# Early expert-weight prefetch in the MoE phase: the ring of w1 buffers goes from four to eight by borrowing `w1d`

A Trainium2 kernel in raw Bass, reviewed for correctness before it was run.

## The reference

~~~python
import numpy as np
import jax
import jax.numpy as jnp
def _softmax(x, axis=-1):
    return jax.nn.softmax(x, axis=axis)
def _gelu(x):
    return jax.nn.gelu(x, approximate=True)
def _silu(x):
    return jax.nn.silu(x)
def _sigmoid(x):
    return jax.nn.sigmoid(x)
def _layernorm(x, axis=-1, eps=1e-05):
    m = jnp.mean(x, axis=axis, keepdims=True)
    v = jnp.var(x, axis=axis, keepdims=True)
    return (x - m) / jnp.sqrt(v + eps)
def _scatter_add(tgt, idx, src, axis=0):
    return tgt.at[idx].add(src)
def _segment_sum(src, seg, n):
    return jax.ops.segment_sum(src, seg, n)
kernel_name = 'mk_seq_postln_d1_jaxref_r8_03d467'
def setup_inputs(seed: int=0):
    np.random.seed(seed)
    _w = jnp.asarray
    def _L0_attn_setup():
        import jax, jax.numpy as jnp
        import numpy as np
        D_MODEL = 128
        D_INNER = 128
        N_HEADS = 16
        HEAD_DIM = D_INNER // N_HEADS
        D_STATE = 16
        DT_RANK = 16
        CHUNK = 64
        PROJ = 2 * D_INNER + 2 * D_STATE * N_HEADS + DT_RANK
        def _forward(x, W_in, dt_W, dt_b, A_log, D_param, W_out, norm_w):
            B, S, _ = x.shape
            H, P, N, K = (N_HEADS, HEAD_DIM, D_STATE, CHUNK)
            proj = x @ W_in.T
            xp = proj[..., :D_INNER]
            z = proj[..., D_INNER:2 * D_INNER]
            o = 2 * D_INNER
            B_ssm = proj[..., o:o + N * H].reshape(B, S, H, N)
            C_ssm = proj[..., o + N * H:o + 2 * N * H].reshape(B, S, H, N)
            dt_low = proj[..., o + 2 * N * H:]
            dt = jax.nn.softplus(dt_low @ dt_W.T + dt_b)
            xp = xp.reshape(B, S, H, P)
            A = -jnp.exp(A_log)
            nC = S // K
            xc = xp.reshape(B, nC, K, H, P)
            dtc = dt.reshape(B, nC, K, H)
            Bc = B_ssm.reshape(B, nC, K, H, N)
            Cc = C_ssm.reshape(B, nC, K, H, N)
            dA = dtc * A
            dAcs = jnp.cumsum(dA, axis=2)
            Lm = jnp.exp(dAcs[:, :, :, None, :] - dAcs[:, :, None, :, :])
            causal = jnp.tril(jnp.ones((K, K), jnp.float32))
            Lm = Lm * causal[None, None, :, :, None]
            scores = jnp.einsum('bcihn,bcjhn->bcijh', Cc, Bc) * Lm * dtc[:, :, None, :, :]
            y_intra = jnp.einsum('bcijh,bcjhp->bcihp', scores, xc)
            decay_to_end = jnp.exp(dAcs[:, :, -1:, :] - dAcs)
            wx = (dtc * decay_to_end)[..., None] * xc
            chunk_state = jnp.einsum('bckhn,bckhp->bchnp', Bc, wx)
            chunk_decay = jnp.exp(dAcs[:, :, -1, :])
            def step(h, inp):
                d, s = inp
                return (d[:, :, None, None] * h + s, h)
            h0 = jnp.zeros((B, H, N, P), jnp.float32)
            _, h_states = jax.lax.scan(step, h0, (jnp.moveaxis(chunk_decay, 1, 0), jnp.moveaxis(chunk_state, 1, 0)))
            h_states = jnp.moveaxis(h_states, 0, 1)
            y_cross = jnp.einsum('bcthn,bchnp,bcth->bcthp', Cc, h_states, jnp.exp(dAcs))
            y = (y_intra + y_cross).reshape(B, S, H, P)
            y = y + xp * D_param[None, None, :, None]
            y = y.reshape(B, S, D_INNER)
            rms = jnp.sqrt(jnp.mean(y * y, axis=-1, keepdims=True) + 1e-06)
            y = y / rms * norm_w
            y = y * jax.nn.silu(z)
            return y @ W_out.T
        key = jax.random.key(seed)
        ks = jax.random.split(key, 6)
        B, S = (4, 512)
        x = jax.random.normal(ks[0], (B, S, D_MODEL), jnp.float32)
        W_in = jax.random.normal(ks[1], (PROJ, D_MODEL), jnp.float32) * 0.02
        dt_W = jax.random.normal(ks[2], (N_HEADS, DT_RANK), jnp.float32) * 0.1
        dt_b = jax.random.normal(ks[3], (N_HEADS,), jnp.float32) * 0.1
        A_log = jnp.full((N_HEADS,), jnp.log(0.5), jnp.float32)
        D_param = jnp.ones((N_HEADS,), jnp.float32)
        W_out = jax.random.normal(ks[4], (D_MODEL, D_INNER), jnp.float32) * 0.02
        norm_w = jnp.ones((D_INNER,), jnp.float32)
        return dict(x=x, W_in=W_in, dt_W=dt_W, dt_b=dt_b, A_log=A_log, D_param=D_param, W_out=W_out, norm_w=norm_w)
    _L0_attn_in = _L0_attn_setup()
    def _L0_ffn_setup():
        import jax, jax.numpy as jnp
        import numpy as np
        B, L, D = (4, 64, 128)
        E, TOP_K = (16, 4)
        F = 4 * D
        key = jax.random.key(seed)
        ks = jax.random.split(key, 6)
        scale = 0.02
        return {'x': jax.random.normal(ks[0], (B, L, D), jnp.float32), 'keys': jax.random.normal(ks[1], (E, D), jnp.float32), 'w1': jax.random.normal(ks[2], (E, F, D), jnp.float32) * scale, 'b1': jnp.zeros((E, F), jnp.float32), 'w2': jax.random.normal(ks[3], (E, D, F), jnp.float32) * scale, 'b2': jnp.zeros((E, D), jnp.float32), 'rw': jax.random.normal(ks[4], (E, D), jnp.float32) * scale, 'rb': jnp.zeros((E,), jnp.float32)}
    _L0_ffn_in = _L0_ffn_setup()
    _d = {'L0_attn_x': _L0_attn_in['x'], 'L0_attn_W_in': _L0_attn_in['W_in'], 'L0_attn_dt_W': _L0_attn_in['dt_W'], 'L0_attn_dt_b': _L0_attn_in['dt_b'], 'L0_attn_A_log': _L0_attn_in['A_log'], 'L0_attn_D_param': _L0_attn_in['D_param'], 'L0_attn_W_out': _L0_attn_in['W_out'], 'L0_attn_norm_w': _L0_attn_in['norm_w'], 'L0_ffn_keys': _L0_ffn_in['keys'], 'L0_ffn_w1': _L0_ffn_in['w1'], 'L0_ffn_b1': _L0_ffn_in['b1'], 'L0_ffn_w2': _L0_ffn_in['w2'], 'L0_ffn_b2': _L0_ffn_in['b2'], 'L0_ffn_rw': _L0_ffn_in['rw'], 'L0_ffn_rb': _L0_ffn_in['rb']}
    _x0 = _d['L0_attn_x']
    _d['L0_attn_x'] = jax.random.normal(jax.random.fold_in(jax.random.key(seed), 1), (1, 2048, 128), dtype=_x0.dtype)
    del _x0
    return _d
def reference(L0_attn_x, L0_attn_W_in, L0_attn_dt_W, L0_attn_dt_b, L0_attn_A_log, L0_attn_D_param, L0_attn_W_out, L0_attn_norm_w, L0_ffn_keys, L0_ffn_w1, L0_ffn_b1, L0_ffn_w2, L0_ffn_b2, L0_ffn_rw, L0_ffn_rb):
    def _L0_attn_ref(x, W_in, dt_W, dt_b, A_log, D_param, W_out, norm_w):
        import jax, jax.numpy as jnp
        import numpy as np
        D_MODEL = 128
        D_INNER = 128
        N_HEADS = 16
        HEAD_DIM = D_INNER // N_HEADS
        D_STATE = 16
        DT_RANK = 16
        CHUNK = 64
        PROJ = 2 * D_INNER + 2 * D_STATE * N_HEADS + DT_RANK
        def _forward(x, W_in, dt_W, dt_b, A_log, D_param, W_out, norm_w):
            B, S, _ = x.shape
            H, P, N, K = (N_HEADS, HEAD_DIM, D_STATE, CHUNK)
            proj = x @ W_in.T
            xp = proj[..., :D_INNER]
            z = proj[..., D_INNER:2 * D_INNER]
            o = 2 * D_INNER
            B_ssm = proj[..., o:o + N * H].reshape(B, S, H, N)
            C_ssm = proj[..., o + N * H:o + 2 * N * H].reshape(B, S, H, N)
            dt_low = proj[..., o + 2 * N * H:]
            dt = jax.nn.softplus(dt_low @ dt_W.T + dt_b)
            xp = xp.reshape(B, S, H, P)
            A = -jnp.exp(A_log)
            nC = S // K
            xc = xp.reshape(B, nC, K, H, P)
            dtc = dt.reshape(B, nC, K, H)
            Bc = B_ssm.reshape(B, nC, K, H, N)
            Cc = C_ssm.reshape(B, nC, K, H, N)
            dA = dtc * A
            dAcs = jnp.cumsum(dA, axis=2)
            Lm = jnp.exp(dAcs[:, :, :, None, :] - dAcs[:, :, None, :, :])
            causal = jnp.tril(jnp.ones((K, K), jnp.float32))
            Lm = Lm * causal[None, None, :, :, None]
            scores = jnp.einsum('bcihn,bcjhn->bcijh', Cc, Bc) * Lm * dtc[:, :, None, :, :]
            y_intra = jnp.einsum('bcijh,bcjhp->bcihp', scores, xc)
            decay_to_end = jnp.exp(dAcs[:, :, -1:, :] - dAcs)
            wx = (dtc * decay_to_end)[..., None] * xc
            chunk_state = jnp.einsum('bckhn,bckhp->bchnp', Bc, wx)
            chunk_decay = jnp.exp(dAcs[:, :, -1, :])
            def step(h, inp):
                d, s = inp
                return (d[:, :, None, None] * h + s, h)
            h0 = jnp.zeros((B, H, N, P), jnp.float32)
            _, h_states = jax.lax.scan(step, h0, (jnp.moveaxis(chunk_decay, 1, 0), jnp.moveaxis(chunk_state, 1, 0)))
            h_states = jnp.moveaxis(h_states, 0, 1)
            y_cross = jnp.einsum('bcthn,bchnp,bcth->bcthp', Cc, h_states, jnp.exp(dAcs))
            y = (y_intra + y_cross).reshape(B, S, H, P)
            y = y + xp * D_param[None, None, :, None]
            y = y.reshape(B, S, D_INNER)
            rms = jnp.sqrt(jnp.mean(y * y, axis=-1, keepdims=True) + 1e-06)
            y = y / rms * norm_w
            y = y * jax.nn.silu(z)
            return y @ W_out.T
        return _forward(x, W_in, dt_W, dt_b, A_log, D_param, W_out, norm_w)
    def _L0_ffn_ref(x, keys, w1, b1, w2, b2, rw, rb):
        import jax, jax.numpy as jnp
        import numpy as np
        B, L, D = (4, 64, 128)
        E, TOP_K = (16, 4)
        F = 4 * D
        diff = x[:, :, None, :] - keys
        dist2 = jnp.sum(diff * diff, axis=-1)
        logits = -dist2 + jnp.einsum('bld,ed->ble', x, rw) + rb
        topv, topi = jax.lax.top_k(logits, TOP_K)
        w = jax.nn.softmax(topv, axis=-1)
        hidden = jax.nn.gelu(jnp.einsum('bld,efd->blef', x, w1) + b1, approximate=False)
        exp_out = jnp.einsum('blef,edf->bled', hidden, w2) + b2
        sel = jnp.take_along_axis(exp_out, topi[..., None], axis=2)
        fused = jnp.sum(w[..., None] * sel, axis=2)
        return fused
    x = L0_attn_x
    x = _layernorm(x + _L0_attn_ref(x, L0_attn_W_in, L0_attn_dt_W, L0_attn_dt_b, L0_attn_A_log, L0_attn_D_param, L0_attn_W_out, L0_attn_norm_w), axis=-1)
    x = _layernorm(x + _L0_ffn_ref(x, L0_ffn_keys, L0_ffn_w1, L0_ffn_b1, L0_ffn_w2, L0_ffn_b2, L0_ffn_rw, L0_ffn_rb), axis=-1)
    return x
_drawn_inputs = setup_inputs
def setup_inputs(seed=0):
    import zlib
    import numpy as np
    out = dict(_drawn_inputs(seed))
    spreads = {'L0_attn_A_log': (-0.6931471824645996, 0.6),
     'L0_attn_D_param': (1.0, 0.6),
     'L0_attn_norm_w': (1.0, 0.6),
     'L0_ffn_b1': (0.0, 0.336),
     'L0_ffn_b2': (0.0, 0.1),
     'L0_ffn_rb': (0.0, 0.8)}
    factors = {'L0_attn_dt_W': 8.0, 'L0_attn_dt_b': 8.0, 'L0_ffn_rw': 8.0}
    for name, (base, spread) in spreads.items():
        noise = np.random.default_rng([zlib.crc32(name.encode()), seed]).standard_normal(out[name].shape)
        drawn = base * np.exp(spread * noise) if base else spread * noise
        out[name] = jnp.asarray(drawn.astype(out[name].dtype))
    for name, factor in factors.items():
        out[name] = (out[name] * factor).astype(out[name].dtype)
    return out
~~~

## The kernel before

This version passed the check below.

Parts that the change does not touch are left out, as marked.

~~~python
from contextlib import ExitStack
import numpy as np
import concourse.bass as bass
from concourse import mybir
ALU = mybir.AluOpType
ACT = mybir.ActivationFunctionType
AX_X = mybir.AxisListType.X
F32 = mybir.dt.float32
BF16 = mybir.dt.bfloat16
I32 = mybir.dt.int32
U32 = mybir.dt.uint32
P = 128
D = 128
S = 2048
NT = S // P
H, HD, NS = 16, 8, 16
Q = 64
NC = P // Q
HH = H // 2
HQ = H // 4
E, TOPK, F = 16, 4, 512
FB = F // P
NP = NT // 2
NA, NB = 4, 10
NF, NM = S * TOPK // P, E // 2
NBLK = NF + NM
EARLY = 5
NE = (EARLY * 2 * P * TOPK - E * (P - 1)) // P + 1
NBF = NF - NE
NBP = NF + 2 * NM
HB = P // 2
WB = F + FB + D
GT = 2
NG = NT // GT
ROW = D + 3 * TOPK
RA, RI, RG = D, D + TOPK, D + 2 * TOPK
SKIP = float(4 * S * TOPK)
EPS_LN, EPS_RMS = 1e-5, 1e-6
class Step:
    def __init__(self, base, unroll, off, peeled):
        self.base, self.unroll, self.off, self.peeled = base, unroll, off, peeled
    def back(self, k):
        return Step(self.base, self.unroll, self.off - k, self.peeled)
    def val(self, mul=1, add=0):
        fixed = self.off * mul + add
        return fixed if self.peeled else self.base * (self.unroll * mul) + fixed
    def count(self):
        return self.val(1, 1)
    def slot(self, ring):
        return self.off % ring
    def dma(self, ring):
        turn = self.off // ring
        return 16 * (turn + 1) if self.peeled else self.base * (16 * (self.unroll // ring)) + 16 * (turn + 1)
    def mixed(self):
        return self.peeled and self.off >= NF
    def entry(self, h):
        return NF + 2 * (self.off - NF) + h
    def rows_got(self, ring):
        early = 16 * ((NE - 1 - self.off % ring) // ring + 1)
        if self.peeled and self.off < NE:
            return 2 * self.dma(ring)
        if not self.mixed():
            return self.dma(ring) + early
        return 16 * (NF // ring) + early + 32 * ((self.off - NF) // ring + 1)
    def live(self, n):
        return not self.peeled or 0 <= self.off < n
    def had(self, k):
        return not self.peeled or self.off >= k
def run_steps(eng, body, n, unroll, lo, last, top=None, first=0):
    hi = lo + (n - lo) // unroll * unroll
    for s in range(first, lo):
        if top and s % unroll == 0:
            top(Step(0, unroll, s, True))
        body(Step(0, unroll, s, True))
# ... lines 75 to 79 left out
    for s in range(hi, last):
        if top and s % unroll == 0:
            top(Step(0, unroll, s, True))
        body(Step(0, unroll, s, True))
def wait_apart(eng, waits, past, past_value):
    waits = [(sem, v if isinstance(v, int) else eng.to_reg(v)) for sem, v in waits]
    eng.wait_ge(past, past_value)
    for sem, v in waits:
        eng.wait_ge(sem, v)
def const_table():
# ... lines 90 to 93 left out
    cols["eids"] = np.tile(np.arange(E), (P, TOPK)) * 1.0
    cols["ebase"] = np.tile(np.arange(E) * S, (P, 1)) * 1.0
    cols["tokid"] = (np.arange(NT)[None] * P + p)[:, :, None] * TOPK + np.arange(TOPK)[None, None] * 1.0
    cols["tokid"] = cols["tokid"].reshape(P, NT * TOPK)
    half = (p >= NF) * 1.0
    place = p - NE - NBF * half
    cols["part"] = p * 1.0
    cols["part_rows"] = p * float(P)
# ... lines 102 to 115 left out
SMALL = {"dt_b": (0, 16), "A_log": (16, 32), "D_param": (32, 48), "rb": (48, 64), "norm_w": (64, 65), "eps": (65, 67),
# ... lines 117 to 128 left out
def block_and_moe(nc, d, debug=None):
    at, _ = const_table()
    with ExitStack() as ctx:
        def sb(name, shape, dt=F32):
            return ctx.enter_context(nc.sbuf_tensor(name, shape, dt))
        def sem(name):
            return ctx.enter_context(nc.semaphore(name))
# ... lines 136 to 151 left out
        kb = sb("kb", [P, E])
        w1s = sb("w1s", [D, E, WB])
        w2s = sb("w2s", [P, E, FB, D])
        zrow = sb("zrow", [P, ROW])
        shared = sb("shared", [P, 8960])
# ... lines 157 to 199 left out
        pos = two("pos", [P, NC, E])
        slf, sli = two("slf", [P, NC, TOPK]), sb("sli", [P, NT, TOPK], I32)
        nbf, cum = sb("nbf", [P, 2, E]), sb("cum", [P, E])
        cnti, nbi = sb("cnti", [P, E], I32), sb("nbi", [P, 2, E], I32)
        fulls, cumu, cumx = sb("fulls", [P, E + 1]), sb("cumu", [P, E]), sb("cumx", [P, E])
        own = sb("own", [P, 2, E])
        ae, aneg = sb("ae", [P, E]), sb("aneg", [P, E])
        cmp_, cnb, eeq, cnn = sb("cmp_", [P, E]), sb("cnb", [P, E]), sb("eeq", [P, E]), sb("cnn", [P, 2, E])
        ev, ib, nbg = sb("ev", [P, 1]), sb("ib", [P, 1]), sb("nbg", [P, 2])
        em, pm = sb("em", [P, NM]), sb("pm", [P, NM])
        ecl, lo_, t1, t2 = (sb(n, [P, 1]) for n in ("ecl", "lo_", "t1", "t2"))
        stt_ = sb("stt_", [P, 1])
        dg = sb("dg", [P, 4, NBP])
        tb = sb("tb", [P, 4, NBP])
        tbi = sb("tbi", [P, 2, NBP], I32)
        rowat = sb("rowat", [P, NBP])
        rp, g1, g2, pen = (sb(n, [P, NBP]) for n in ("rp", "g1", "g2", "pen"))
        warm = sb("warm", [P, 1])
        RB = 4
        used[0] = 0
        xb = [view(ROW) for i in range(RB)]
        w1c01 = [view(WB) for i in range(2)]
        xbT = [view(P), view(P)]
        hT = [view(F), view(F)]
        sel8 = two("sel8", [P, 2, TOPK])
        idg = [sb(f"idg{i}", [P, 2]) for i in range(RB)]
        idi = [sb(f"idi{i}", [P, 1], I32) for i in range(RB)]
        yb = [view(D), view(D)]
        yw = [view(D) for i in range(RB)]
        w1c = w1c01 + [view(WB) for i in range(RB - 2)]
        w1d = [view(WB) for i in range(RB)]
        w2d = [view(FB, D) for i in range(2)]
        w1f, w2f = w1s[:].rearrange("p e f -> p (e f)"), w2s[:].rearrange("p e f d -> p (e f d)")
        def group_view(a, base, g, width):
            n = GT * width
            return a[:, base + g * n:base + (g + 1) * n].rearrange("p (t w) -> p t w", t=GT)
        y4 = [group_view(w1f, 0, g, TOPK * D) for g in range(NG)]
        s4, o4 = ([group_view(w2f, k * NT * D, g, D) for g in range(NG)] for k in range(2))
        bn4, mv4 = view(NT, 6), view(NT, 2)
        ve4, rv4, sh4 = (sb(n, [P, NT]) for n in ("ve4", "rv4", "sh4"))
        bank = [ctx.enter_context(nc.psum_tensor(f"bank{i}", [P, 512], F32)) for i in range(8)]
        late = (bank[6], bank[1])
        def turned_rows():
            return bank[7][:, 0:P]
        def hidden_bank(u):
            return bank[3 + u]
        def out_bank(u):
            return (bank[2], bank[0])[u][:, 0:D]
        early_cnt, early_tab = bank[6][:, 320:320 + E], bank[1][:, 320:320 + 2 * NE]
        xrows = nc.dram_tensor("xrows", (E * S, ROW), F32, kind="Internal").ap()
        yrows = nc.dram_tensor("yrows", (S * TOPK, D), F32, kind="Internal").ap()
        def c(name):
            return cst[:, at[name][0]:at[name][1]]
        def sm(name):
            return small[:, SMALL[name][0]:SMALL[name][1]]
        ident = c("ident")
        Z_BANKS, DT_BANKS = (6, 1, 6, 1), (6, 1)
        def decay_sums(g):
            return bank[5][:, P:2 * P] if g == 0 else bank[1][:, 0:2 * (NB - NA) * H]
        def chunk_totals(g, k):
            w = (NA, NB - NA, NT - NB)[g] * H
            return bank[7][:, k * w:(k + 1) * w] if g == 0 else bank[1][:, (2 + k) * w:(3 + k) * w]
        ld = {k: sem("ld_" + k) for k in "cst small dtlow xT0 xT1 xT2 xT3 win wout k xp w1 w2 b2".split()}
        zero_set, zero_out = sem("zero_set"), sem("zero_out")
        z_mm, sil_act, wxd_done, xTp_pool = sem("z_mm"), sem("sil_act"), sem("wxd_done"), sem("xTp_pool")
# ... lines 265 to 268 left out
        ksq_done, ksq_mm, kb_done, wo_done0, set_dve, ones_dve, bf_done = (
            sem(n) for n in "ksq_done ksq_mm kb_done wo_done0 set_dve ones_dve bf_done".split())
        names = ("cbt_mm pj_mm st_mm sc_mm yc_mm yi_mm y_mm xd_mm yt_mm wo_mm x2t_mm lg_mm pos_mm "
                 "xz_dve sum_dve h_dve sm0_dve sm1_dve ys_dve y_dve yg_dve res_dve bn_dve mv_dve x2_dve xr_dve xq_dve lg_dve "
                 "mx_dve ix_dve gd_dve oh_dve msk_dve pk_dve acc1_dve acc_dve pl_dve ohs_dve slf_dve sli_dve gsum_dve gr_dve gate_dve "
# ... lines 274 to 277 left out
        cnt0_mm, c1, tb0_mm, var_dve, rv_pool, ge_pool = (sem(n) for n in "cnt0_mm c1 tb0_mm var_dve rv_pool ge_pool".split())
        names3 = "bt_mm h_mm yb_mm bt_act w1_dve w2_act ht_act yb_dve yw_act c_id id_dve gt_dve"
        s3 = {n: sem(n) for n in names3.split()}
        got = sems("got", RB)
        put = sems("put", RB)
        names4 = "sum_fin c_fin sh_fin bn_fin ag_fin ln_fin pow_fin o_fin"
# ... lines 284 to 286 left out
        LINKS_DG = 15
        N3, LO3 = NBLK + 2, (NE + 7) // 4 * 4
        DT_GROUPS = ((0, NA), (NA, NT))
        GROUPS = ((0, NA), (NA, NB), (NB, NT))
# ... lines 291 to 293 left out
        def pair(stage, m_, first=0):
            if first <= m_ < NP:
                stage(m_)
        def expert_of(engine, b):
            return expert_at(engine, b.val())
        def expert_at(engine, k):
            _, regs = nc.values_load_multi_w_load_instructions(
                tbi[0:1, 0, bass.ds(k, 1)], engines=[engine], min_val=0,
                max_val=E - 1, skip_runtime_bounds_check_because="the table holds counts cut to E - 1")
            return regs[0]
        @block.sync
        def _(sp):
            def load(k, dst, src):
                sp.dma_start(dst, src).then_inc(ld[k], 16)
            load("dtlow", dtlow[:], d["dtlow"])
            load("win", winT[:], d["winT"])
            for g in range(2, 4):
                load(f"xT{g}", xT_all[:, g * 4 * P:(g + 1) * 4 * P], d["xT"][:, g * 4 * P:(g + 1) * 4 * P])
            for k, dst, src in (("cst", cst, "consts"), ("k", kT, "kT"), ("wout", woutT, "woutT"), ("xp", xp_all, "xp")):
                load(k, dst[:], d[src])
            sp.wait_ge(zero_set, 1)
            sp.dma_start(xrows.rearrange("(e r) w -> r e w", e=E)[0:P, :, :],
                         zrow[:].unsqueeze(1).broadcast_to([P, E, ROW])).then_inc(zero_out, 16)
            sp.dma_start(w1s[:, :, 0:F + FB], d["w1T"]).then_inc(ld["w1"], 16)
            sp.dma_start(w1s[:, :, F + FB:WB], d["b2"].partition_broadcast(P).rearrange("p (e f) -> p e f", e=E)
                         ).then_inc(ld["b2"], 16)
            sp.dma_start(w2s[:], d["w2T"]).then_inc(ld["w2"], 16)
            sp.wait_ge(tab_done, 1)
            sp.wait_ge(s1["yi_mm"], NT - 2)
            sp.wait_ge(ld["w1"], 16)
            sp.wait_ge(ld["b2"], 16)
            def weights_in(b):
                if b >= RB:
                    sp.wait_ge(s3["ht_act"], b - RB + 1)
                    sp.wait_ge(s3["yb_dve"], b - RB + 1)
                ex = sp.value_load(tbi[0:1, 0, b:b + 1], min_val=0, max_val=E - 1)
                sp.dma_start(w1c[b % RB][:], w1s[:, bass.ds(ex, 1), :].rearrange("p o f -> p (o f)")).then_inc(got[b % RB], 16)
            weights_in(0)
            weights_in(1)
            for k in range(TOPK):
                sp.wait_ge(sent[k], 16 * 2 * EARLY)
            def rows_in(s):
                b = s
                if not b.live(NBLK):
                    return
                if b.peeled and b.off == NE:
                    sp.wait_ge(tab_done, 2)
                    for k in range(TOPK):
                        sp.wait_ge(sent2[k], 16 * (NT - 2 * EARLY))
                if b.had(RB):
                    sp.wait_ge(s3["bt_mm"], b.back(RB).count())
                    sp.wait_ge(s3["gt_dve"], b.back(RB).count())
                if b.mixed():
                    for h in range(2):
                        r = sp.value_load(tbi[0:1, 1, bass.ds(b.entry(h), 1)], min_val=0, max_val=E * S - HB)
                        sp.dma_start(xb[b.slot(RB)][h * HB:(h + 1) * HB, :], xrows[bass.ds(r, HB), :]
                                     ).then_inc(got[b.slot(RB)], 16)
                    return
                r = sp.value_load(tbi[0:1, 1, bass.ds(b.val(), 1)], min_val=0, max_val=E * S - P)
                sp.dma_start(xb[b.slot(RB)][:], xrows[bass.ds(r, P), :]).then_inc(got[b.slot(RB)], 16)
                if b.peeled and 1 <= b.off < NE - 1:
                    if b.off == 1:
                        sp.wait_ge(s1["sc_mm"], NT)
                        sp.wait_ge(s1["yc_mm"], NT - 2)
                    weights_in(b.off + 1)
            run_steps(sp, rows_in, NF, 4, LO3, NBLK)
            for j in range(RB):
                sp.wait_ge(put[j], 16 * ((NBLK + RB - 1 - j) // RB))
            for g in range(NG):
                sp.dma_start(y4[g], yrows.rearrange("(g t p k) d -> g p t (k d)", g=NG, t=GT, k=TOPK)[g]
                             ).then_inc(y4in[g], 16)
            for g in range(NG):
                sp.wait_ge(sf["o_fin"], g + 1)
                for s in range(2):
                    sp.dma_start(d["out"].rearrange("(g s q i) d -> g s i q d", g=NG, s=2, q=NC)[g, s],
                                 o4[g][s * Q:(s + 1) * Q, :, :]).then_inc(oout, 16)
            sp.wait_ge(oout, 16 * 2 * NG)
        @block.tensor
        def _(pe):
            mm = pe.matmul
            def after(done, n):
                if n > 0:
                    pe.wait_ge(done, n)
            made = {"project": 0, "y_intra": 0}
            def dt_products(g):
                lo, hi = DT_GROUPS[g]
                if g == 1:
                    pe.wait_ge(sil_act, 4)
                for t in range(lo, hi):
                    if t % 4 == 0:
                        pe.wait_ge(ld[f"xT{t // 4}"], 16)
                    m = mm(bank[DT_BANKS[g]][:, t * H:(t + 1) * H], xT_all[:, t * P:(t + 1) * P], wdt[:, :], start=True, stop=True)
                m.then_inc(dtp_mm, 1)
            def decays(g):
                lo, hi = GROUPS[g]
                w = (hi - lo) * H
# ... lines 390 to 460 left out
            def y_cross(t):
# ... lines 462 to 469 left out
                for j in range(2):
                    for q in range(NC):
                        m = mm(bank[5][s * Q:(s + 1) * Q, q * D + j * 64:q * D + (j + 1) * 64], cb[t % 4][:, j, q * Q:(q + 1) * Q],
                               hs[t % 4][:, q, j, :], start=(j == 0 and q == 0), stop=False, skip_group_check=True)
                m.then_inc(s1["yc_mm"], 1)
            def y_intra(t):
                pe.wait_ge(s1["b_act"], made["project"])
                after(s1["yit_act"], t)
                made["y_intra"] += 1
                for a in (0, 2, 1, 3):
                    if a < 2:
                        pe.wait_ge(s1[f"sm{a}_dve"], t + 1)
                    for c_ in range(4):
                        h = 4 * a + c_
                        m = mm(bank[0][32 * c_:32 * c_ + NC * HD, a * Q:(a + 1) * Q], xz[t % 4][:, h * NC * HD:(h + 1) * NC * HD],
                               sc[t % 4][:, h, :], start=True, stop=True, skip_group_check=True)
                m.then_inc(s1["yi_mm"], 1)
            def y_back(t):
                s = t % 2
# ... lines 489 to 569 left out
            def early_blocks():
                pe.wait_ge(c1, 13)
                pe.wait_ge(s1["pl_dve"], EARLY + 1)
                mm(early_tab.rearrange("p (k b) -> p k b", k=2), ones[:, :], dg[:, 0:2, 0:NE], start=True, stop=True
                   ).then_inc(tb0_mm, 1)
            def counts():
# ... lines 576 to 581 left out
                   start=True, stop=True).then_inc(tb_mm, 1)
            for s in range(1, NP):
                tile(project, 2 * s, first=2)
                tile(project_cb, 2 * s, first=4)
                tile(scores, 2 * s - 1)
                tile(y_cross, 2 * s - 2)
                pair(y_transpose, s - 2)
                tile(y_cross, 2 * s - 1)
                pair(out_product, s - 2)
                tile(y_intra, 2 * s - 2)
                tile(scores, 2 * s, first=2)
                if s == EARLY + 2:
                    early_counts()
                tile(project, 2 * s + 1, first=3)
                tile(states, 2 * s, first=2)
                pair(x2_transpose, s - 2)
                tile(project_cb, 2 * s + 1, first=3)
                pair(router, s - 2)
                tile(y_intra, 2 * s - 1)
                tile(states, 2 * s + 1, first=3)
                tile(y_back, 2 * s - 2)
                tile(y_back, 2 * s - 1)
                if s == EARLY + 2:
                    pe.wait_ge(c1, 1)
                pair(skip_products, s - 1)
                pair(positions, s - 2)
            def rows_transpose(b):
                pe.wait_ge(got[b.slot(RB)], b.rows_got(RB))
                if b.had(1):
                    pe.wait_ge(s3["bt_act"], b.back(1).count())
                pe.transpose(turned_rows(), xb[b.slot(RB)][:, 0:D], ident).then_inc(s3["bt_mm"], 1)
            def hidden(b):
                u, w = b.slot(2), w1c[b.slot(RB)]
                pe.wait_ge(s3["bt_act"], b.count())
                if not (b.peeled and b.off < NE):
                    pe.wait_ge(s3["w1_dve"], b.val(1, 1 - NE))
                if b.had(2):
                    pe.wait_ge(s3["ht_act"], b.back(2).count())
                if b.mixed():
                    for f in range(FB):
                        for h, wh in enumerate((w, w1d[b.slot(RB)])):
                            m = mm(hidden_bank(u)[:, f * P + h * HB:f * P + (h + 1) * HB], wh[:, f * P:(f + 1) * P],
                                   xbT[u][:, h * HB:(h + 1) * HB], start=True, stop=True, skip_group_check=True)
                    m.then_inc(s3["h_mm"], 1)
                    return
                for f in range(FB):
                    m = mm(hidden_bank(u)[:, f * P:(f + 1) * P], w[:, f * P:(f + 1) * P], xbT[u][:, :], start=True, stop=True)
                m.then_inc(s3["h_mm"], 1)
            def expert_out(b):
                u = b.slot(2)
                if b.mixed():
                    ex = expert_at(mybir.EngineType.PE, b.entry(0))
                    pe.wait_ge(s3["w2_act"], b.off - NF + 1)
                    pe.wait_ge(s3["ht_act"], b.count())
                    pe.wait_ge(s3["yb_dve"], b.back(2).count())
                    for f in range(FB):
                        for h in range(2):
                            m = mm(out_bank(u)[h * HB:(h + 1) * HB, :], hT[u][:, f * P + h * HB:f * P + (h + 1) * HB],
                                   w2d[u][:, f, :] if h else w2s[:, bass.ds(ex, 1), f, :], start=(f == 0), stop=(f == FB - 1),
                                   skip_group_check=True)
                    m.then_inc(s3["yb_mm"], 1)
                    return
                ex = expert_of(mybir.EngineType.PE, b)
                pe.wait_ge(s3["ht_act"], b.count())
                if b.had(2):
                    pe.wait_ge(s3["yb_dve"], b.back(2).count())
                for f in range(FB):
                    m = mm(out_bank(u), hT[u][:, f * P:(f + 1) * P], w2s[:, bass.ds(ex, 1), f, :],
                           start=(f == 0), stop=(f == FB - 1))
                m.then_inc(s3["yb_mm"], 1)
            def step3(s):
# ... lines 653 to 698 left out
            blocks()
            for b in range(16, NE):
                moe(b)
            pe.wait_ge(tab_done, 2)
            run_steps(pe, step3, NF - 1, 4, LO3, N3, first=NE)
            pe.wait_ge(s3["bt_act"], NBLK)
            pe.wait_ge(s3["ht_act"], NBLK)
            pe.wait_ge(s3["yb_dve"], NBLK)
            for g in range(NG):
                mm(bank[g][:, 0:GT * D].rearrange("p (t d) -> p t d", t=GT), ident,
# ... lines 709 to 718 left out
        def _(ve):
# ... lines 720 to 789 left out
            def take_x(t):
                ve.wait_ge(fB_dve, 1 + (t >= NA) + (t >= NB))
                ve.wait_ge(s1["pj_mm"], t + 1)
                after(s1["yi_mm"], t - 3)
                tt(xz[t % 4][:].rearrange("p (h q w) -> p q h w", h=H, q=NC),
                   by_head(bank[0][:, 0:D]).unsqueeze(1).broadcast_to([P, NC, H, HD]),
# ... lines 796 to 803 left out
            def carry_scale(t, q):
                k = t * NC + q
                after(s1["yc_mm"], t - 3 + q)
                ve.wait_ge(gm_dve, 1 + (k >= NA * NC - 1) + (k >= NB * NC - 1))
                ve.wait_ge(s1["sum_dve"], k + 1)
                to = hs[t % 4][:, 1, :, :] if q == 0 else hs[(t + 1) % 4][:, 0, :, :]
                tt(to.rearrange("p j (h w) -> p (j h) w", h=HH), st[q][:].rearrange("p j (h w) -> p (j h) w", h=HH),
                   gm[:, k, :].unsqueeze(2).broadcast_to([P, H, HD]), ALU.mult).then_inc(s1["h_dve"], 1)
            def causal(t, r):
                ve.wait_ge(s1["sc_mm"], t + 1)
                after(s1["yi_mm"], t - 3)
                heads = sc[t % 4].rearrange("p (j r h) i -> p j r h i", j=2, r=2)[:, :, r, :, :]
                tt(heads, bank[3 + r][:, :].rearrange("p (j h i) -> p j h i", j=2, h=HQ),
# ... lines 817 to 866 left out
            def root_of_var(m_):
                if m_ == NP - 1:
                    ve.wait_ge(rv_pool, 1)
                else:
                    ve.wait_ge(s1["rv_act"], m_ + 1)
            def normed(m_):
# ... lines 873 to 937 left out
            def gates(m_):
                if m_ == NP - 1:
                    ve.wait_ge(ge_pool, 1)
                else:
                    ve.wait_ge(s1["ge_act"], m_ + 1)
                ve.tensor_reduce(gsum[m_ % 2][:], ge[m_ % 2][:], AX_X, ALU.add).then_inc(s1["gsum_dve"], 1)
# ... lines 944 to 961 left out
            ve.memset(fulls[:, 0:1], 0.0)
            ve.memset(pen[:, 0:NE], 0.0)
            ve.memset(gs[:, NT * NC - 1, :], 0.0).then_inc(set_dve, 1)
            ve.wait_ge(ld["small"], 16)
# ... lines 966 to 1009 left out
            def early_cut():
                ve.wait_ge(c1, 4)
                ts_(fulls[:, 1:E + 1], cum[:], float(NE), None, ALU.min).then_inc(c1, 1)
            def early_place():
                ve.wait_ge(c1, 5)
# ... lines 1015 to 1030 left out
            def early_diag():
                ve.wait_ge(c1, 12)
                ts_(dg[:, 0, 0:NE], ident[:, 0:NE], ev[:, 0:1], None, ALU.mult)
                ts_(dg[:, 1, 0:NE], ident[:, 0:NE], lo_[:, 0:1], None, ALU.mult).then_inc(c1, 1)
            def early_table():
                ve.wait_ge(tb0_mm, 1)
                ve.tensor_copy(tb[:, 0, 0:NE], early_tab[:, 0:NE])
                ve.tensor_copy(tbi[:, :, 0:NE], early_tab.rearrange("p (k b) -> p k b", k=2)).then_inc(tab_done, 1)
            def last_var():
                ve.wait_ge(s1["mv_dve"], NP)
# ... lines 1041 to 1105 left out
            cnt = own[:, 0, :]
            cols = slice(NE, NBP)
            def units():
                ve.wait_ge(cnt_mm, 1)
# ... lines 1110 to 1169 left out
            def rows_of():
                linked()
                ve.tensor_copy(tbi[:, 0, cols], tb[:, 0, cols])
                ts_(rp[:, NE:NF], tb[:, 1, NE:NF], c("part"), None, ALU.add)
                ts_(rp[:, NF:NBP], tb[:, 1, NF:NBP], c("part64"), None, ALU.add)
                mark(stt(out=rowat[:, cols], in0=tb[:, 0, cols], scalar=float(S), in1=tb[:, 1, cols], op0=ALU.mult, op1=ALU.add))
# ... lines 1176 to 1194 left out
            def ids(b):
                u, r = b.slot(2), b.slot(RB)
                x = xb[r]
                ve.wait_ge(got[r], b.rows_got(RB))
                if b.had(2):
                    ve.wait_ge(s3["gt_dve"], b.back(2).count())
                eid = em[:, b.off - NF:b.off - NF + 1] if b.mixed() else tb[:, 0, bass.ds(b.val(), 1)]
                stt(out=sel8[u][:], in0=x[:, RA:RI].unsqueeze(1).broadcast_to([P, 2, TOPK]), scalar=eid,
                    in1=x[:, RI:ROW].rearrange("p (w k) -> p w k", w=2), op0=ALU.is_equal,
# ... lines 1204 to 1209 left out
            def row_ids(b):
                r = b.slot(RB)
                ve.wait_ge(s3["gt_dve"], b.count())
                if b.had(RB):
                    ve.wait_ge(put[r], b.back(RB).dma(RB))
                skip = pm[:, b.off - NF:b.off - NF + 1] if b.mixed() else pen[:, bass.ds(b.val(), 1)]
                tt(idi[r][:], idg[r][:, 0:1], skip, ALU.add).then_inc(s3["id_dve"], 1)
            def take_w1(b):
                r = b.slot(RB)
                if b.peeled and b.off < NE:
                    return
                if b.had(RB):
                    ve.wait_ge(s3["ht_act"], b.back(RB).count())
                    ve.wait_ge(s3["yb_dve"], b.back(RB).count())
                if b.mixed():
                    for h, to in enumerate((w1c[r], w1d[r])):
                        ex = expert_at(mybir.EngineType.DVE, b.entry(h))
                        m = ve.tensor_copy(to[:], w1s[:, bass.ds(ex, 1), :].rearrange("p o f -> p (o f)"))
                    m.then_inc(s3["w1_dve"], 1)
                    return
                ve.tensor_copy(w1c[r][:], w1s[:, bass.ds(expert_of(mybir.EngineType.DVE, b), 1), :].rearrange("p o f -> p (o f)")
                               ).then_inc(s3["w1_dve"], 1)
            def out_bias(b):
                u = b.slot(2)
                ve.wait_ge(s3["yb_mm"], b.count())
                if b.had(2):
                    ve.wait_ge(s3["yw_act"], b.back(2).count())
                if b.mixed():
                    for h, wh in enumerate((w1c[b.slot(RB)], w1d[b.slot(RB)])):
                        r = slice(h * HB, (h + 1) * HB)
                        m = tt(yb[u][r, :], out_bank(u)[r, :], wh[r, F + FB:WB], ALU.add)
                    m.then_inc(s3["yb_dve"], 1)
                    return
                tt(yb[u][:], out_bank(u), w1c[b.slot(RB)][:, F + FB:WB], ALU.add).then_inc(s3["yb_dve"], 1)
            def step3(s):
                for fn, lag in ((ids, 0), (take_w1, -1), (row_ids, 2), (out_bias, 2)):
                    if s.back(lag).live(NBLK):
                        fn(s.back(lag))
            def moe(b):
                step3(Step(0, 4, b, True))
            causal0(15)
            causal1(15)
            residual(6)
            res_stats(6)
            res_moments(6)
            early_table()
            ve.wait_ge(ld["w1"], 16)
            ve.wait_ge(ld["b2"], 16)
            ve.wait_ge(s1["yi_mm"], NT - 2)
            ve.wait_ge(tab_done, 1)
            normed(6)
            square_sums(6)
            count_chosen(5)
            logits(6)
            best(6)
            best_ids(6)
            below_best(6)
            one_hot(6)
            pack_ids(6)
            chosen(6)
            y_scale(7)
            y_add(7)
            gates(6)
            place(6)
            slots(6)
            gated(7)
# ... lines 1276 to 1330 left out
            halves()
            for b in range(18, NE - 1):
                moe(b)
            ve.wait_ge(tab_done, 2)
            run_steps(ve, step3, NF - 1, 4, LO3, N3, first=NE - 1)
            def sums(g):
                ve.wait_ge(y4in[g], 16)
# ... lines 1338 to 1358 left out
        def _(ac):
# ... lines 1360 to 1388 left out
            def cb_copy(t):
                after(s1["yc_mm"], t - 3)
                after(s1["sc_mm"], t - 3)
                ac.wait_ge(s1["cbt_mm"], t + 1)
# ... lines 1393 to 1404 left out
            def yiT_copy(t):
                ac.wait_ge(s1["yi_mm"], t + 1)
                after(s1["y_mm"], t - 1)
                act(yiT[t % 2][:], bank[0][:, 0:NC * D], cp).then_inc(s1["yit_act"], 1)
# ... lines 1409 to 1466 left out
            input_decay(1)
            output_decay(1)
            output_decay(0)
            chunk_decay(1)
            cb_copy(2)
            take_b(1)
            input_decay(2)
            output_decay(2)
            chunk_decay(2)
            for s in range(1, NP):
                pair(log_ms, s - 2)
                pair(inv_rms, s - 2)
                tile(block_diag, 2 * s, first=2)
                pair(yT_copy, s - 2)
                tile(take_b, 2 * s, first=2)
                tile(cb_copy, 2 * s, first=4)
                tile(yiT_copy, 2 * s - 2)
                pair(log_var, s - 2)
                pair(inv_dev, s - 2)
                pair(x2_copy, s - 2)
                tile(take_b, 2 * s + 1, first=3)
                tile(cb_copy, 2 * s + 1, first=3)
                tile(yiT_copy, 2 * s - 1)
                tile(block_diag, 2 * s + 1, first=3)
                pair(gate_exp, s - 2)
                pair(square, s - 1)
            def bt_copy(b):
                ac.wait_ge(s3["bt_mm"], b.count())
                if b.had(2):
                    ac.wait_ge(s3["h_mm"], b.back(2).count())
                act(xbT[b.slot(2)][:], turned_rows(), cp).then_inc(s3["bt_act"], 1)
            def gelu(b):
                u, w = b.slot(2), w1c[b.slot(RB)]
                ac.wait_ge(s3["h_mm"], b.count())
                if b.had(2):
                    ac.wait_ge(s3["yb_mm"], b.back(2).count())
                if b.mixed():
                    for f in range(FB):
                        for h, wh in enumerate((w, w1d[b.slot(RB)])):
                            at_h = slice(f * P + h * HB, f * P + (h + 1) * HB)
                            m = act(hT[u][:, at_h], hidden_bank(u)[:, at_h], ACT.Gelu, bias=wh[:, F + f:F + f + 1])
                    m.then_inc(s3["ht_act"], 1)
                    return
                for f in range(FB):
                    m = act(hT[u][:, f * P:(f + 1) * P], hidden_bank(u)[:, f * P:(f + 1) * P], ACT.Gelu,
                            bias=w[:, F + f:F + f + 1])
                m.then_inc(s3["ht_act"], 1)
            def take_w2(b):
                if not b.mixed():
                    return
                if b.off >= NF + 2:
                    ac.wait_ge(s3["yb_mm"], b.back(2).count())
                else:
                    ac.wait_ge(ld["w2"], 16)
                ex = expert_at(mybir.EngineType.Activation, b.entry(1))
                act(w2d[b.slot(2)][:].rearrange("p f d -> p (f d)"), w2s[:, bass.ds(ex, 1), :, :].rearrange("p o f d -> p (o f d)"),
                    cp).then_inc(s3["w2_act"], 1)
            def weigh(b):
                u, r = b.slot(2), b.slot(RB)
                ac.wait_ge(s3["yb_dve"], b.count())
                ac.wait_ge(s3["gt_dve"], b.count())
                if b.had(RB):
                    ac.wait_ge(put[r], b.back(RB).dma(RB))
                act(yw[r][:], yb[u][:], cp, scale=idg[r][:, 1:2]).then_inc(s3["yw_act"], 1)
            def step3(s):
                for fn, lag in ((bt_copy, -1), (take_w2, 0), (gelu, 0), (weigh, 2)):
# ... lines 1533 to 1581 left out
        def _(po):
# ... lines 1583 to 1587 left out
            def send_one(m_, i):
                g, k = 2 * m_ + i // TOPK, i % TOPK
                po.indirect_dma_start(out=xrows, out_offset=bass.IndirectOffsetOnAxis(ap=sli[:, g, k:k + 1], axis=0),
                                      in_=rows_all[:, g, :], in_offset=None).then_inc((sent if m_ < EARLY else sent2)[k], 16)
            def send(m_):
                ready(m_)
# ... lines 1594 to 1602 left out
            def give(b):
                r = b.slot(RB)
                wait_apart(po, [(s3["yw_act"], b.count()), (s3["id_dve"], b.count())], zero_out, 16)
                po.indirect_dma_start(out=yrows, out_offset=bass.IndirectOffsetOnAxis(ap=idi[r][:, 0:1], axis=0),
                                      in_=yw[r][:, :], in_offset=None, bounds_check=S * TOPK - 1,
                                      oob_is_err=False).then_inc(put[r], 16)
# ... lines 1609 to 1632 left out
_OUT = ((1, 2048, 128), "float32")
def kernel(**inputs):
# ... lines 1635 to 1643 left out
    host = {
# ... lines 1645 to 1653 left out
        "w1T": flat(_np.concatenate([a["L0_ffn_w1"].transpose(2, 0, 1),
                                     a["L0_ffn_b1"].reshape(E, FB, P).transpose(2, 0, 1)], 2)),
        "w2T": flat(a["L0_ffn_w2"].transpose(2, 0, 1).reshape(FB, P, E, D).transpose(1, 2, 0, 3)),
        "b2": flat(a["L0_ffn_b2"].reshape(-1)),
    }
    nc = _bacc.Bacc("TRN2", target_bir_lowering=False, num_devices=1)
    d = {n: nc.dram_tensor(f"in_{n}", v.shape, _mybir.dt.from_np(v.dtype), kind="ExternalInput").ap() for n, v in host.items()}
    d["out"] = nc.dram_tensor("out_0", (S, D), F32, kind="ExternalOutput").ap()
# ... lines 1662 to 1665 left out
~~~

## The change

The first NE = 25 expert blocks receive their first-layer weights by an SBUF-to-SBUF DMA on the sync queue. Until now they went into the four `w1c` buffers, so a load had to wait until the block four earlier was finished. The `w1d` buffers stand idle until the mixed blocks at the end, so early blocks now rotate over `w1c + w1d`, eight buffers, and a load waits only for the block eight earlier. `weights_of` gives each reader the right buffer, and the sync engine waits for all of `yc_mm` and `yi_mm` before it fills the upper part of `shared`.

~~~diff
--- before.py
+++ after.py
@@ -228,8 +228,12 @@
         yw = [view(D) for i in range(RB)]
         w1c = w1c01 + [view(WB) for i in range(RB - 2)]
         w1d = [view(WB) for i in range(RB)]
         w2d = [view(FB, D) for i in range(2)]
+        def early_weights(b):
+            return (w1c + w1d)[b % (2 * RB)]
+        def weights_of(b):
+            return early_weights(b.off) if b.peeled and b.off < NE else w1c[b.slot(RB)]
         w1f, w2f = w1s[:].rearrange("p e f -> p (e f)"), w2s[:].rearrange("p e f d -> p (e f d)")
         def group_view(a, base, g, width):
             n = GT * width
             return a[:, base + g * n:base + (g + 1) * n].rearrange("p (t w) -> p t w", t=GT)
@@ -322,13 +326,13 @@
             sp.wait_ge(s1["yi_mm"], NT - 2)
             sp.wait_ge(ld["w1"], 16)
             sp.wait_ge(ld["b2"], 16)
             def weights_in(b):
-                if b >= RB:
-                    sp.wait_ge(s3["ht_act"], b - RB + 1)
-                    sp.wait_ge(s3["yb_dve"], b - RB + 1)
+                if b >= 2 * RB:
+                    sp.wait_ge(s3["ht_act"], b - 2 * RB + 1)
+                    sp.wait_ge(s3["yb_dve"], b - 2 * RB + 1)
                 ex = sp.value_load(tbi[0:1, 0, b:b + 1], min_val=0, max_val=E - 1)
-                sp.dma_start(w1c[b % RB][:], w1s[:, bass.ds(ex, 1), :].rearrange("p o f -> p (o f)")).then_inc(got[b % RB], 16)
+                sp.dma_start(early_weights(b)[:], w1s[:, bass.ds(ex, 1), :].rearrange("p o f -> p (o f)")).then_inc(got[b % RB], 16)
             weights_in(0)
             weights_in(1)
             for k in range(TOPK):
                 sp.wait_ge(sent[k], 16 * 2 * EARLY)
@@ -353,9 +357,10 @@
                 sp.dma_start(xb[b.slot(RB)][:], xrows[bass.ds(r, P), :]).then_inc(got[b.slot(RB)], 16)
                 if b.peeled and 1 <= b.off < NE - 1:
                     if b.off == 1:
                         sp.wait_ge(s1["sc_mm"], NT)
-                        sp.wait_ge(s1["yc_mm"], NT - 2)
+                        sp.wait_ge(s1["yc_mm"], NT)
+                        sp.wait_ge(s1["yi_mm"], NT)
                     weights_in(b.off + 1)
             run_steps(sp, rows_in, NF, 4, LO3, NBLK)
             for j in range(RB):
                 sp.wait_ge(put[j], 16 * ((NBLK + RB - 1 - j) // RB))
@@ -610,9 +615,9 @@
                 if b.had(1):
                     pe.wait_ge(s3["bt_act"], b.back(1).count())
                 pe.transpose(turned_rows(), xb[b.slot(RB)][:, 0:D], ident).then_inc(s3["bt_mm"], 1)
             def hidden(b):
-                u, w = b.slot(2), w1c[b.slot(RB)]
+                u, w = b.slot(2), weights_of(b)
                 pe.wait_ge(s3["bt_act"], b.count())
                 if not (b.peeled and b.off < NE):
                     pe.wait_ge(s3["w1_dve"], b.val(1, 1 - NE))
                 if b.had(2):
@@ -1239,9 +1244,9 @@
                         r = slice(h * HB, (h + 1) * HB)
                         m = tt(yb[u][r, :], out_bank(u)[r, :], wh[r, F + FB:WB], ALU.add)
                     m.then_inc(s3["yb_dve"], 1)
                     return
-                tt(yb[u][:], out_bank(u), w1c[b.slot(RB)][:, F + FB:WB], ALU.add).then_inc(s3["yb_dve"], 1)
+                tt(yb[u][:], out_bank(u), weights_of(b)[:, F + FB:WB], ALU.add).then_inc(s3["yb_dve"], 1)
             def step3(s):
                 for fn, lag in ((ids, 0), (take_w1, -1), (row_ids, 2), (out_bias, 2)):
                     if s.back(lag).live(NBLK):
                         fn(s.back(lag))
@@ -1495,9 +1500,9 @@
                 if b.had(2):
                     ac.wait_ge(s3["h_mm"], b.back(2).count())
                 act(xbT[b.slot(2)][:], turned_rows(), cp).then_inc(s3["bt_act"], 1)
             def gelu(b):
-                u, w = b.slot(2), w1c[b.slot(RB)]
+                u, w = b.slot(2), weights_of(b)
                 ac.wait_ge(s3["h_mm"], b.count())
                 if b.had(2):
                     ac.wait_ge(s3["yb_mm"], b.back(2).count())
                 if b.mixed():
~~~

## The check

The check is the build for the chip, then a run in the instruction-level simulator with its race detector on. The run must end, and the outputs must be finite and agree with the reference within bounds. The ways it can end:

A. it passes
B. a data race: two accesses to the same memory (SBUF, PSUM or DRAM) that nothing orders, a PSUM bank conflict among them
C. a semaphore race: a wait that different increments can meet, or an increment or clear that is not ordered with a wait and can change what the wait sees
D. deadlock or hang: instructions wait on each other for ever, whether the build finds the cycle, the simulator stops, or the run times out
E. NaN or inf turns up in an output or on the way
F. wrong values: finite, but they differ from the reference by more than the check allows
G. a read of memory that was never written or still holds another tile's data, or an access out of bounds
H. the build refuses the kernel: no space, an operand or instruction that the hardware rules do not allow, or a check of the builder such as low-precision accumulation
I. the chip stops the program with an error

## The review, before the run

Constants: NF = 64, NE = 25, RB = 4, WB = 644, LO3 = 32, NBLK = 72.

**Least trusted: the `got` semaphores.** The data ring grew to eight, but `weights_in` still signals `got[b % RB]`, four semaphores shared with the row loads. `rows_transpose` (PE) and `ids` (DVE) both wait for `rows_got`, which for early blocks is `2 * self.dma(ring)` = 32·(b//4 + 1). That total means "rows and weights of b landed" if nothing from block b+4 can increment the same semaphore before both engines pass the wait.

Before the change, `weights_in(b)` waited for `ht_act` and `yb_dve` ≥ b-3. Block b-4 had then gone through PE, ACT and DVE, so both waits on `got` were past. Now it waits for b-7, and not at all for b < 8.

Other orderings that could stand in:
- `rows_in(b)` waits for `bt_mm` and `gt_dve` ≥ b-3, which would suffice. However, `weights_in(b.off + 1)` runs one step earlier, at the end of `rows_in(b-1)`, whose waits reach only b-4, that is blocks 0 to b-5. Block b-4 is not covered.
- b = 4: `rows_in(3)` has no `had(RB)` wait and `weights_in(4)` has none. Pending on `got[0]` are w0, r0 and w4, 16 each, and the wait for block 0 is 32. The pairs {w0, r0}, {w0, w4} and {r0, w4} all meet it. The new `yi_mm` and `yc_mm` waits say nothing of DVE's `ids(0)`, since the visible DVE code runs through `gated(7)` with no MoE step.
- b = 8: `weights_in(8)` needs `ht_act`, `yb_dve` ≥ 1, and `rows_in(7)` needs `bt_mm`, `gt_dve` ≥ 4. Block 4 waits for `got[0]` ≥ 64. Block 0 gives 32, and w4 + w8 give 32 more without r4.
- The pattern holds through `weights_in(24)` against block 20.

Sharing the sync queue does not help. The Trainium skill's DMA page says completion is not FIFO per issuing engine, and that two in-flight DMAs sharing one semaphore can fill each other's count. The kernel respects this elsewhere: `sent` and `sent2` are split, and `put` is reissued only after its wait.

**Data ring of eight.** Safe in itself. Block b-8's `ht_act` covers PE's weight read and ACT's bias read, and `yb_dve` covers `out_bias`.

**Hand-over to `take_w1`.** Safe. Block 25 writes `w1c[1]`, last used by 17. Blocks 26 and 27 follow 18 and 19. Block 28 writes `w1c[0]`, last used by 24, and waits for 24. Mixed blocks reach `w1d` long after 20–23.

**Readers.** `hidden`, `gelu` and `out_bias` all use `weights_of`. Mixed and loop steps still get `w1c[b.slot(RB)]`, and unpeeled steps lie past NE.

**Overlay of `shared`.** `w1d` occupies columns 5184 to 7760 and is now written while the tail of the first phase runs. Scores, `y_cross` and `y_intra` are covered by `sc_mm`, `yc_mm` and `yi_mm` ≥ 16. Any buffer read later, such as one for `y_back`, would be exposed; the layout is in omitted lines, so a smaller data-race risk stays. No views were added, so space is unchanged at 8912 of 8960.

**Deadlock.** The new waits precede the loads of block 2. DVE runs `y_add(7)` before its MoE steps, and `expert_out(2)` needs `yb_dve` ≥ 1, so PE should finish `y_intra(15)` in time. Unlikely.

**Final counts and numerics.** `got` totals are unchanged: 25 weight loads, with the `early` term of `rows_got` still right. The copied values are the same. If the simulated DMAs land in issue order, the numbers would be right, but no ordering proves the wait.

Chances: A 0.13, B 0.11, C 0.68, D 0.04, E 0.01, F 0.01, G 0.01, H 0.01, I 0.00.

Forecast: C.

## The result

The version failed with a semaphore race.

~~~text
SemaphoreRace: SP (I-211) increments semaphore 230:got0 from 32 to 48 and is not ordered after PE (I-2617)'s wait for it >= 32, which can be met by SP (I-84) (incremented it to 16), SP (I-118) (incremented it to 32) and also by SP (I-118) (incremented it to 32) and this update: on hardware the wait may pass after either.
~~~

## The repair

A later version passed the same check. Against the failing version:

~~~diff
--- before.py
+++ after.py
@@ -349,24 +349,24 @@
                     sp.wait_ge(s3["gt_dve"], b.back(RB).count())
                 if b.mixed():
                     for h in range(2):
                         r = sp.value_load(tbi[0:1, 1, bass.ds(b.entry(h), 1)], min_val=0, max_val=E * S - HB)
                         sp.dma_start(xb[b.slot(RB)][h * HB:(h + 1) * HB, :], xrows[bass.ds(r, HB), :]
                                      ).then_inc(got[b.slot(RB)], 16)
                     return
                 r = sp.value_load(tbi[0:1, 1, bass.ds(b.val(), 1)], min_val=0, max_val=E * S - P)
                 sp.dma_start(xb[b.slot(RB)][:], xrows[bass.ds(r, P), :]).then_inc(got[b.slot(RB)], 16)
-                if b.peeled and 1 <= b.off < NE - 1:
-                    if b.off == 1:
+                if b.peeled and 2 <= b.off < NE:
+                    if b.off == 2:
                         sp.wait_ge(s1["sc_mm"], NT)
                         sp.wait_ge(s1["yc_mm"], NT)
                         sp.wait_ge(s1["yi_mm"], NT)
-                    weights_in(b.off + 1)
+                    weights_in(b.off)
             run_steps(sp, rows_in, NF, 4, LO3, NBLK)
             for j in range(RB):
                 sp.wait_ge(put[j], 16 * ((NBLK + RB - 1 - j) // RB))
             for g in range(NG):
                 sp.dma_start(y4[g], yrows.rearrange("(g t p k) d -> g p t (k d)", g=NG, t=GT, k=TOPK)[g]
                              ).then_inc(y4in[g], 16)
             for g in range(NG):
                 sp.wait_ge(sf["o_fin"], g + 1)
                 for s in range(2):
~~~

## Which parts matter

Each of these was run through the same check:

- only the part of the repair at lines 358 to 359 (from `if b.peeled and 1 <= b.off < NE - 1:`) of the failing version: failed with a semaphore race, as before
- only the part of the repair at lines 363 to 363 (from `weights_in(b.off + 1)`) of the failing version: failed with a data race ("RaceCondition: Single-core race (core 0) / WRITE(shared) without proper synchronization with prior op WRITE(shared) that updates got1 to 16, but this WRITE only waited on got1 >= 0. Both are SDMA packets (numbered per (queue, engine) ring, over the whole run, in the order their producers registered them): prior is packets on HWDGE queue of SP (qSPDynamicHW) engines 0,1,2,3,4,5,6,7,8,9,10,11,12,13,14,15 (#13 on engine 0); current is packets on HWDGE queue of SP (qSPDynamicHW) engines 0,1,2,3,4,5,6,7,8,9,10,11,12,13,14,15 (#16 on engine 0): same ring (engi")

## Why

**The fault.** The failing version moved the early weight loads to a ring of eight buffers but left their completion semaphore on a ring of four. `weights_in(b)` still ends in `.then_inc(got[b % RB], 16)`, and the row loads use the same four semaphores. For an early block, PE's `rows_transpose` and DVE's `ids` wait for `rows_got`, which is `2 * self.dma(ring)`, or 32 for blocks 0 to 3. That value is meant to say that both the rows and the weights of the block have landed.

**Counting `got0`.** In SP's code order the increments are:
- `weights_in(0)`: 0 to 16, which is I-84.
- The row load of block 0: 16 to 32, which is I-118.
- `weights_in(4)`, called at the end of `rows_in(3)`: 32 to 48, which is I-211.

The PE wait for 32 is that of block 0. If block 0's weights are late, its rows plus block 4's weights also make 32. This is the alternative that the message prints.

**What let block 4's load run so early.** The old condition in `weights_in` was `ht_act` and `yb_dve` at least b - 3. Block b - 4 had then been through PE, ACT and DVE, so its waits on `got` were over. That wait protected the buffer and, as a side effect, the semaphore. The new condition is b - 7, and below b = 8 there is none.

The wait in `rows_in` for `bt_mm` and `gt_dve` of `b.back(RB)` could have done the job, but `weights_in(b.off + 1)` runs one trip ahead of it. `rows_in(3)` does not wait there at all, since `had(RB)` is false. In later trips it covers blocks up to b - 5, while the semaphore's previous user is b - 4.

**The repair.** `weights_in(b.off)` now follows block b's own row load. For b ≥ 4, SP has by then waited for `bt_mm` ≥ b - 3. That count comes from the transpose that PE issues behind its `got` wait. SP has also waited for `gt_dve` ≥ b - 3, which comes from DVE's handling of the same block (its increment is in omitted lines). Both loads of block b are therefore issued after the waits of block b - 4 have passed. This is a real ordering, not a silenced check, and the ring of eight stays.

**The parts.** Lines 358 to 359 alone still failed with a semaphore race. They move the range to 2 through 24 but keep `b.off + 1`, so block 4's load still sits in `rows_in(3)`. They would also never load block 2 and would add a load for block 25.

Line 363 alone failed with a data race. With the old range 1 through 23 it loads block 1 a second time, into a buffer whose first load (`got1` to 16) is still pending, and it never loads block 24. That fault comes earlier in SP's order than block 4's load, so the run does not show whether line 363 alone clears `got0`. By reading, line 363 supplies the ordering and line 358 keeps the set of blocks loaded in the loop at 2 to 24. Line 359 keeps the phase-end waits in front of the first load in the loop.

**Unrelated lines.** `early_weights`, `weights_of`, the three readers and the waits for all of `yc_mm` and `yi_mm` stand unchanged in the version that passed.

**Not settled.** No output of the failing version is shown. By reading, a separate set of eight semaphores for the weight loads, one per buffer and waited for besides `got`, could be another cure if that many are free (not run). A separate set of four would not be: block 4's load would still reuse the semaphore of block 0's load before the wait for it is known to have passed.

## On a chip

Yes, it could do harm: PE could transpose rows, or multiply by weights, of a block that has not fully landed. The Trainium skill's "DMA: Bandwidth & Descriptors" says that two in-flight DMAs sharing a semaphore can fill each other's count, and reports stale data seen on trn2. How often this kernel's timing would hit that window is not shown.

## The review in hindsight

The review was right in letter and cause. The deciding step was to ask whether any other wait replaced the removed one: "`rows_in(b)` waits for `bt_mm` and `gt_dve` ≥ b-3, which would suffice. However, `weights_in(b.off + 1)` runs one step earlier". That is exactly the trip by which the repair moves the call.

It also worked out block 4 on `got[0]` and listed {r0, w4} among the pairs that meet 32, which is the pair the tool prints.

One small gap: for block 4 it argued from DVE's `ids(0)`, while the tool named PE's wait. On the PE side, none of SP's waits before `weights_in(4)` is on a semaphore that `rows_transpose(0)` increments; the first `bt_mm` wait is in `rows_in(4)`. Whether the wait for `yi_mm` ≥ NT orders the two depends on whether PE issues `rows_transpose(0)` before `y_intra(15)`, which is in omitted lines; the tool's message shows that nothing orders them.

## What to carry to other kernels

When a buffer ring is made deeper, recount the semaphores that signal it: a reuse wait often also keeps the next increment away from a count that others still wait on. For each DMA increment that can take a reused semaphore past a count that others still wait on, find the wait on the issuing engine that proves those waits have passed or the counted loads have landed, and check the exact trip in which it stands. Being on the same queue is no substitute, since the skill's DMA page says completion is not FIFO per issuing engine. When a call moves by one trip, move its range with it: the run with only the call's index changed loaded one block twice and failed with a data race.
